# A change to a kernel

A Trainium2 kernel in Tile. Each change is traced through the code before it is run; then its result is given, and at the end why.

## The inputs

The reference program's inputs, by name, type and shape:

~~~text
x: float32 [16, 1024, 256]
adj: int32 [1024, 1024]
L0_gnn_W: float32 [256, 256]
L0_gnn_a: float32 [128]
L1_gnn_W: float32 [256, 256]
L1_gnn_a: float32 [512, 1]
L2_gnn_W: float32 [256, 256]
L2_gnn_a: float32 [4, 128]
L3_gnn_W: float32 [256, 256]
L3_gnn_a: float32 [512, 1]
~~~

## The kernel

This version passes the check below.

~~~python
import math
from contextlib import ExitStack
import concourse.bass as bass
import concourse.tile as tile
from concourse import mybir
from concourse._compat import with_exitstack
from concourse.masks import make_identity
F32 = mybir.dt.float32
BF16 = mybir.dt.bfloat16
I32 = mybir.dt.int32
U8 = mybir.dt.uint8
AF = mybir.ActivationFunctionType
ALU = mybir.AluOpType
AX = mybir.AxisListType
PSUM = bass.MemoryType.PSUM
P = 128
EPS = 1e-5
SHIFT = 60.0
EXP_SHIFT = math.exp(SHIFT)
STREAMS = 4
WBUFS = 19
PREPARATION = (0, 0, 1, 2, 3, 3, 4, 4, 5, 5, 5, 5, 6, 6, 7, 7, 8, 9)
LAYERS = [
    (4, 0.2, 0, 0),
    (1, 0.2, 0, 0),
    (4, 0.2, 128, 1),
    (1, 0.01, 0, 1),
]
@with_exitstack
def kernel_body(ctx: ExitStack, tc: tile.TileContext, x, adj, ws, avs, out):
    nc = tc.nc
    B, N, F = x.shape
    C = N // P
    K = F // P
    HALF = C // 2
    const = ctx.enter_context(tc.tile_pool(name="const", bufs=1))
    ident = const.tile([P, P], F32, name="ident")
    make_identity(nc, ident)
    neghalf = const.tile([P, C], F32, name="neghalf")
    nc.gpsimd.memset(neghalf, -0.5)
    half1 = const.tile([P, 1], F32, name="half1")
    nc.gpsimd.memset(half1, 0.5)
    ones = const.tile([P, P], F32, name="ones")
    nc.gpsimd.memset(ones, 1.0)
    masks = [const.tile([P, C, N], U8, name=f"mask{i}") for i in range(2)]
    wx = []
    for l, (H, _, _, _) in enumerate(LAYERS):
        wx.append(const.tile([P, K, F + 2 * H], F32, name=f"wx{l}"))
    nbias = [const.tile([P, 1], F32, name=f"nbias{l}") for l in range(len(LAYERS))]
    rbias = [const.tile([P, 1], F32, name=f"rbias{l}") for l in range(len(LAYERS))]
    with tc.tile_pool(name="wprep", bufs=2) as wp, tc.tile_pool(
        name="wpsum", bufs=2, space=PSUM
    ) as wps:
        for l, (H, slope, hs, _) in enumerate(LAYERS):
            D = F // H
            nc.sync.dma_start(out=wx[l][:, :, 0:F], in_=ws[l].rearrange("(k p) f -> p k f", p=P))
            a_bc = wp.tile([P, 2, H, D], F32, name="a_bc")
            for part in range(2):
                nc.scalar.dma_start(
                    out=a_bc[:, part],
                    in_=bass.AP(tensor=avs[l].tensor, offset=avs[l].offset + part * D,
                                ap=[[0, P], [hs, H], [1, D]]),
                )
            for k in range(K):
                for part in range(2):
                    prod = wp.tile([P, H, D], F32, name="prod")
                    nc.vector.tensor_mul(
                        prod, wx[l][:, k, 0:F].rearrange("p (h d) -> p h d", h=H), a_bc[:, part])
                    nc.vector.tensor_reduce(
                        wx[l][:, k, F + part * H:F + (part + 1) * H], prod, AX.X, ALU.add)
            sq = wp.tile([P, K, H], F32, name="sq")
            wd = wx[l][:, :, F + H:F + 2 * H]
            nc.vector.tensor_tensor(sq, wd, wd, op=ALU.mult)
            pn = wps.tile([P, H], F32, name="pn")
            for k in range(K):
                nc.tensor.matmul(pn, lhsT=ones, rhs=sq[:, k, :], start=(k == 0),
                                 stop=(k == K - 1))
            bound = wp.tile([P, 1], F32, name="bound")
            nc.vector.tensor_reduce(bound, pn, AX.X, ALU.max)
            nc.gpsimd.tensor_tensor(bound, bound, half1, op=ALU.pow)
            nc.vector.tensor_scalar(nbias[l], bound, -16.01 * slope, None, op0=ALU.mult)
            nc.vector.tensor_scalar(rbias[l], bound, -16.01 * (1.0 - slope), SHIFT,
                                    op0=ALU.mult, op1=ALU.add)
    with tc.tile_pool(name="mprep", bufs=2) as mp, tc.tile_pool(
        name="mpsum", bufs=2, space=PSUM
    ) as mps:
        identb = mp.tile([P, P], BF16, name="identb", bufs=1)
        nc.vector.tensor_copy(identb, ident)
        for ic in range(C):
            a_raw = mp.tile([P, N], I32, name="a_raw")
            nc.sync.dma_start(out=a_raw, in_=adj[ic * P:(ic + 1) * P, :])
            sgn = mp.tile([P, N], BF16, name="sgn")
            nc.vector.tensor_scalar(sgn, a_raw, -1.0, 1.0, op0=ALU.max, op1=ALU.min)
            pm = mps.tile([P, C, P], BF16, name="pm")
            for jc in range(C):
                nc.tensor.transpose(pm[:, jc, :], sgn[:, jc * P:(jc + 1) * P], identb)
            for m, op in ((0, ALU.is_gt), (1, ALU.not_equal)):
                nc.vector.tensor_scalar(masks[m][:, :, ic * P:(ic + 1) * P], pm, 0.0, None, op0=op)
    xpool = ctx.enter_context(tc.tile_pool(name="xpool", bufs=STREAMS))
    prep = ctx.enter_context(tc.tile_pool(name="prep", bufs=2))
    small = ctx.enter_context(tc.tile_pool(name="small", bufs=4))
    work = ctx.enter_context(tc.tile_pool(name="work", bufs=2))
    ps_g = ctx.enter_context(tc.tile_pool(name="ps_g", bufs=2, space=PSUM))
    ps_acc = ctx.enter_context(tc.tile_pool(name="ps_acc", bufs=2, space=PSUM))
    dram = ctx.enter_context(tc.tile_pool(name="dram", bufs=4, space=bass.MemoryType.DRAM))
    ps_p = ctx.enter_context(tc.tile_pool(name="ps_p", bufs=2, space=PSUM))
    L = len(LAYERS)
    steps = order_of_steps(B, L)
    xs = {}
    state = [dict() for _ in steps]
    def load(b):
        xs[b] = xpool.tile([P, C, F], F32, name="x")
        nc.sync.dma_start(out=xs[b], in_=x[b].rearrange("(c p) f -> p c f", p=P))
    def preparation(n):
        b, l = steps[n]
        H, slope, _, _ = LAYERS[l]
        D = F // H
        st = state[n]
        def stats(half):
            if half == 0:
                st["mv"] = small.tile([P, C, 2], F32, name="mv")
                st["bn"] = small.tile([P, C, 6], F32, name="bn")
            for c in range(half * HALF, (half + 1) * HALF):
                nc.vector.bn_stats(st["bn"][:, c, :], xs[b][:, c, :])
                nc.vector.bn_aggr(st["mv"][:, c, :], st["bn"][:, c, :])
            if half == 1:
                rstd = st["rstd"] = small.tile([P, C], F32, name="rstd")
                nc.gpsimd.tensor_scalar(rstd, st["mv"][:, :, 1], EPS, None, op0=ALU.add)
                nc.gpsimd.tensor_tensor(rstd, rstd, neghalf, op=ALU.pow)
                shift = st["shift"] = small.tile([P, C], F32, name="shift")
                nc.gpsimd.tensor_tensor(shift, st["mv"][:, :, 0], rstd, op=ALU.mult)
                nc.gpsimd.tensor_scalar(shift, shift, -1.0, None, op0=ALU.mult)
        def normalise(half):
            xn = st["xn", half] = prep.tile([P, HALF, F], F32, name="t4", bufs=3)
            for q in range(HALF):
                c = half * HALF + q
                nc.scalar.activation(xn[:, q, :], xs[b][:, c, :], AF.Identity,
                                     bias=st["shift"][:, c:c + 1], scale=st["rstd"][:, c:c + 1])
        def transpose(half, k):
            if k == 0:
                st["hT", half] = prep.tile([P, K, HALF * P], F32, name="hT")
            pt = ps_p.tile([P, HALF, P], F32, name="pp")
            for q in range(HALF):
                nc.tensor.transpose(pt[:, q, :], st["xn", half][:, q, k * P:(k + 1) * P], ident)
            nc.scalar.activation(st["hT", half][:, k, :], pt.rearrange("p q i -> p (q i)"),
                                 AF.Relu)
        def project(c):
            if c == 0:
                st["whx"] = prep.tile([P, C, H, D + 1], F32, name="whx", bufs=3)
                st["sd"] = small.tile([P, C, 2 * H], F32, name="sd")
            whx = st["whx"]
            half, q = divmod(c, HALF)
            pw = ps_p.tile([P, F + 2 * H], F32, name="pp")
            for k in range(K):
                nc.tensor.matmul(pw, lhsT=st["hT", half][:, k, q * P:(q + 1) * P],
                                 rhs=wx[l][:, k, :], start=(k == 0), stop=(k == K - 1))
            nc.scalar.activation(whx[:, c, :, D], pw[:, F + H:F + 2 * H], AF.Exp, bias=nbias[l],
                                 scale=slope)
            nc.scalar.activation(st["sd"][:, c, :], pw[:, F:F + 2 * H], AF.Copy)
            if H == 1:
                nc.scalar.activation(whx[:, c, 0, 0:D], pw[:, 0:D], AF.Copy,
                                     scale=whx[:, c, 0, D:D + 1])
            else:
                nc.scalar.activation(whx[:, c, :, 0:D],
                                     pw[:, 0:F].rearrange("p (h d) -> p h d", h=H), AF.Copy)
                nc.gpsimd.tensor_tensor(whx[:, c, :, 0:D], whx[:, c, :, 0:D],
                                        whx[:, c, :, D:D + 1].to_broadcast([P, H, D]),
                                        op=ALU.mult)
        def factors():
            sd = st["sd"]
            rcol = st["rcol"] = small.tile([P, C, H], F32, name="rcol")
            nc.scalar.activation(rcol, sd[:, :, H:2 * H], AF.Exp, bias=rbias[l],
                                 scale=1.0 - slope)
            gcol = st["gcol"] = small.tile([P, C, H], F32, name="gcol")
            nc.scalar.activation(gcol, sd[:, :, 0:H], AF.Exp, bias=rbias[l],
                                 scale=-(1.0 - slope))
            nc.gpsimd.tensor_scalar(gcol, gcol, EXP_SHIFT, None, op0=ALU.min)
        def rows():
            pt = ps_p.tile([C * H, P], F32, name="pp")
            nc.tensor.transpose(pt, st["gcol"].rearrange("p c h -> p (c h)"), ident)
            gT = small.tile([C * H, P], F32, name="gT", bufs=2)
            nc.scalar.activation(gT, pt, AF.Copy)
            st["grow"] = dram.tile([H, C, P], F32, name="grow")
            nc.sync.dma_start(out=st["grow"].rearrange("h c i -> c h i"), in_=gT)
        out = [lambda: stats(0), lambda: stats(1), lambda: normalise(0), lambda: normalise(1)]
        for half in range(2):
            out += [lambda half=half, k=k: transpose(half, k) for k in range(K)]
            out += [lambda c=c: project(c) for c in range(half * HALF, (half + 1) * HALF)]
        return list(zip(PREPARATION, out + [factors, rows], strict=True))
    def fetch(n, h):
        gs = state[n]["gs", h] = work.tile([P, N], F32, name="gs", bufs=2)
        nc.sync.dma_start(out=gs, in_=state[n]["grow"][h].rearrange("c i -> (c i)")
                          .partition_broadcast(P))
    def broadcast(n, h):
        g = state[n]["g", h] = ps_g.tile([P, N], F32, name="g")
        nc.scalar.activation(g, state[n]["gs", h], AF.Copy)
    def weights(n, h, jc):
        w = state[n]["w", h, jc] = work.tile([P, N], F32, name="w", bufs=WBUFS)
        nc.vector.scalar_tensor_tensor(w, state[n]["g", h], state[n]["rcol"][:, jc, h:h + 1],
                                       masks[LAYERS[steps[n][1]][3]][:, jc, :],
                                       op0=ALU.max, op1=ALU.mult)
    def aggregate(n, h, i0, per):
        H = LAYERS[steps[n][1]][0]
        D = F // H
        st = state[n]
        if h == 0 and i0 == 0:
            st["y"] = work.tile([P, C, H, D + 1], F32, name="y")
        acc = ps_acc.tile([P, per, D + 1], F32, name="acc")
        cols = P // 2 if H > 1 else P
        for q in range(per):
            for jc in range(C):
                for o in range((i0 + q) * P, (i0 + q + 1) * P, cols):
                    nc.tensor.matmul(acc[o % P:o % P + cols, q, :],
                                     lhsT=st["w", h, jc][:, o:o + cols],
                                     rhs=st["whx"][:, jc, h, :], start=(jc == 0),
                                     stop=(jc == C - 1))
        nc.scalar.activation(st["y"][:, i0:i0 + per, h, :], acc, AF.Copy)
    def finish(n):
        b, l = steps[n]
        H = LAYERS[l][0]
        D = F // H
        st = state[n]
        def views(half):
            s = slice(half * HALF, (half + 1) * HALF)
            return (xs[b][:, s, :].rearrange("p c (h d) -> p (c h) d", h=H),
                    st["y"][:, s, :, 0:D].rearrange("p c h d -> p (c h) d"),
                    st["r"][:, s, :].rearrange("p c h -> p (c h)"))
        def divide():
            st["r"] = small.tile([P, C, H], F32, name="r")
            nc.vector.reciprocal(st["r"], st["y"][:, :, :, D])
        def scaled(half):
            xh, yh, r = views(half)
            nc.gpsimd.tensor_tensor(yh, yh, r[:, :, None].to_broadcast([P, HALF * H, D]),
                                    op=ALU.mult)
            if l < L - 1:
                e = st["e", half] = prep.tile([P, HALF * H, D], F32, name="t4", bufs=3)
                nc.gpsimd.tensor_scalar(e, yh, 0.0, -3.0e38, op0=ALU.min, op1=ALU.max)
        def exponential(half):
            if l < L - 1:
                nc.scalar.activation(st["e", half], st["e", half], AF.Exp)
        def add(half):
            xh, yh, r = views(half)
            if l < L - 1:
                e = st["e", half]
                nc.vector.scalar_tensor_tensor(e, e, -1.0, yh, op0=ALU.add, op1=ALU.max)
                nc.gpsimd.tensor_add(xh, xh, e)
                return
            nc.vector.scalar_tensor_tensor(xh, yh, 0.0, xh, op0=ALU.max, op1=ALU.add)
            nc.sync.dma_start(
                out=out[b, half * HALF * P:(half + 1) * HALF * P, :].rearrange(
                    "(c p) f -> p c f", p=P), in_=xs[b][:, half * HALF:(half + 1) * HALF, :])
            if half == 1 and b + STREAMS < B:
                load(b + STREAMS)
        return [(0, divide), (0, lambda: scaled(0)), (1, lambda: scaled(1)),
                (1, lambda: exponential(0)), (2, lambda: exponential(1)),
                (2, lambda: add(0)), (3, lambda: add(1))]
    def groups(n):
        if LAYERS[steps[n][1]][0] == 1:
            return [(0, i, 1) for i in range(C)]
        return [(h, i, HALF) for h in range(LAYERS[steps[n][1]][0]) for i in (0, HALF)]
    tiles = [(n, h, jc) for n, (b, l) in enumerate(steps) for h in range(LAYERS[l][0])
             for jc in range(C)]
    place = {t: i for i, t in enumerate(tiles)}
    done = {"tiles": 0, "g": 0, "gs": 0, "free": 0, "prepared": 0, "wanted": 0}
    agenda = []
    def prepare(upto):
        while agenda and (agenda[0][0] <= upto or agenda[0][1] < done["wanted"]):
            _, n, piece, last = agenda.pop(0)
            piece()
            if last:
                done["prepared"] = n + 1
                fetch_heads()
    def plan(n, at):
        new = preparation(n)
        agenda.extend((at + k, n, piece, i == len(new) - 1) for i, (k, piece) in enumerate(new))
        agenda.sort(key=lambda a: a[:2])
    def fetch_heads():
        while done["gs"] < min(done["g"] + 2 * C, len(tiles)):
            n, h, _ = tiles[done["gs"]]
            if n >= done["prepared"]:
                break
            fetch(n, h)
            done["gs"] += C
    def emit_tiles(upto, must=False):
        while done["tiles"] < min(upto, len(tiles)):
            i = done["tiles"]
            while done["g"] <= min(i + C // 2, len(tiles) - 1):
                n, h, _ = tiles[done["g"]]
                if n >= done["prepared"]:
                    if i < done["g"] or not must:
                        break
                    done["wanted"] = n + 1
                    prepare(-1)
                broadcast(n, h)
                done["g"] += C
                fetch_heads()
            if i >= done["g"]:
                return
            weights(*tiles[i])
            done["tiles"] += 1
    for b in range(STREAMS):
        load(b)
    ready_at = [-1] * len(steps)
    last = {}
    for n, (b, l) in enumerate(steps):
        ready_at[n] = last.get(b % STREAMS, -9)
        last[b % STREAMS] = n
    for n in range(2):
        plan(n, -99)
        prepare(0)
    ending = []
    with tc.manual_schedule():
        for n in range(len(steps)):
            for k, (h, i0, per) in enumerate(groups(n)):
                if n + 2 < len(steps) and k == (0 if ready_at[n + 2] < n - 1 else 4):
                    plan(n + 2, 8 * n + k)
                emit_tiles(place[n, h, C - 1] + 1, must=True)
                aggregate(n, h, i0, per)
                if i0 + per == C:
                    done["free"] = place[n, h, C - 1] + 1
                while ending and ending[0][0] <= k:
                    ending.pop(0)[1]()
                prepare(8 * n + k)
                ahead = 4 if per > 1 else 2
                emit_tiles(min(done["tiles"] + ahead, done["free"] + WBUFS))
            for _, piece in ending:
                piece()
            ending = finish(n)
        for _, piece in ending:
            piece()
def order_of_steps(B, L):
    depth = B // STREAMS * L
    one = [[(k // L * STREAMS + s, k % L) for k in range(depth)] for s in range(STREAMS)]
    at = [0] * STREAMS
    turns = [0, 1, 2, 0, 3, 2] + [0, 1, 2, 3] * depth
    steps = []
    for s in turns:
        if at[s] < depth:
            steps.append(one[s][at[s]])
            at[s] += 1
    return steps
_OUT = ((16, 1024, 256), "float32")
def kernel(**inputs):
    import numpy as np
    import concourse.bacc as bacc
    from concourse.bass_utils import run_bass_kernel_spmd
    nc = bacc.Bacc("TRN2", target_bir_lowering=False, num_devices=1)
    arrays, aps = {}, {}
    for name, a in inputs.items():
        a = np.ascontiguousarray(a)
        arrays[f"in_{name}"] = a
        aps[name] = nc.dram_tensor(f"in_{name}", a.shape, mybir.dt.from_np(a.dtype),
                                   kind="ExternalInput").ap()
    out = nc.dram_tensor("out_0", _OUT[0], mybir.dt.from_np(np.dtype(_OUT[1])),
                         kind="ExternalOutput").ap()
    with tile.TileContext(nc) as tc:
        kernel_body(tc, aps["x"], aps["adj"], [aps[f"L{l}_gnn_W"] for l in range(4)],
                         [aps[f"L{l}_gnn_a"] for l in range(4)], out)
    r = run_bass_kernel_spmd(nc, [arrays], core_ids=[0])
    return r.results[0]["out_0"]
~~~

## The check

Each version is built for the chip and then run in the instruction-level simulator with its race detector on. The run must end, and the outputs must be finite and agree with the reference within bounds. A version can fail by a data race, a semaphore race, a deadlock, NaN or inf, wrong values, a read of memory that it has not written, or a refusal by the build. The simulator fills memory that was never written with NaN and refuses most reads of bytes that still belong to an earlier tile. Tile gives a tile its slot at its first write; tiles of one tag take their slots in the order in which the code first writes them, while other ready work may be reordered; a deadlock over slots is found when the kernel is built. The race detector takes semaphore waits and drains, with what follows from them, as order. Queue order serves between TensorE's matmuls and transposes, except in the row-tile case below; on another engine it does not order a compute instruction's write after an earlier compute instruction's read, whatever the distance. It also counts as data races, when nothing orders them, two engines on one PSUM bank and 32-partition quadrant, reads included; two matmuls from different row tiles of one tiling mode into one bank and quadrant; and two Pool instructions in which different Q7 cores both read or both write the same 16 partitions, the cores being counted from each operand's start partition. A wait on an engine's compute instruction covers its earlier compute instructions. Most reads of SBUF or PSUM bytes last written under another tensor's name are refused, padding included.

## Change 1, to the kernel above

~~~diff
--- before.py
+++ after.py
@@ -18,8 +18,11 @@
 SHIFT = 60.0
 EXP_SHIFT = math.exp(SHIFT)
 STREAMS = 4
-WBUFS = 19
-PREPARATION = (0, 0, 1, 2, 3, 3, 4, 4, 5, 5, 5, 5, 6, 6, 7, 7, 8, 9)
+WBUFS = 17
+PREPARATION = {
+    1: (0, (0, 0, 2, 3, 4, 4, 5, 5, 6, 6, 6, 6, 7, 7, 8, 8, 9, 10, 10, 12)),
+    4: (-4, (0, 0, 2, 3, 4, 4, 7, 7, 7, 7, 7, 7, 9, 9, 9, 9, 10, 11, 11, 13)),
+}
 LAYERS = [
     (4, 0.2, 0, 0),
     (1, 0.2, 0, 0),
@@ -96,7 +99,7 @@
                 nc.tensor.transpose(pm[:, jc, :], sgn[:, jc * P:(jc + 1) * P], identb)
             for m, op in ((0, ALU.is_gt), (1, ALU.not_equal)):
                 nc.vector.tensor_scalar(masks[m][:, :, ic * P:(ic + 1) * P], pm, 0.0, None, op0=op)
-    xpool = ctx.enter_context(tc.tile_pool(name="xpool", bufs=STREAMS))
+    xpool = ctx.enter_context(tc.tile_pool(name="xpool", bufs=STREAMS + 1))
     prep = ctx.enter_context(tc.tile_pool(name="prep", bufs=2))
     small = ctx.enter_context(tc.tile_pool(name="small", bufs=4))
     work = ctx.enter_context(tc.tile_pool(name="work", bufs=2))
@@ -109,7 +112,6 @@
     xs = {}
     state = [dict() for _ in steps]
     def load(b):
-        xs[b] = xpool.tile([P, C, F], F32, name="x")
         nc.sync.dma_start(out=xs[b], in_=x[b].rearrange("(c p) f -> p c f", p=P))
     def preparation(n):
         b, l = steps[n]
@@ -131,7 +133,7 @@
                 nc.gpsimd.tensor_tensor(shift, st["mv"][:, :, 0], rstd, op=ALU.mult)
                 nc.gpsimd.tensor_scalar(shift, shift, -1.0, None, op0=ALU.mult)
         def normalise(half):
-            xn = st["xn", half] = prep.tile([P, HALF, F], F32, name="t4", bufs=3)
+            xn = st["xn", half] = prep.tile([P, HALF, F], F32, name="xn")
             for q in range(HALF):
                 c = half * HALF + q
                 nc.scalar.activation(xn[:, q, :], xs[b][:, c, :], AF.Identity,
@@ -186,19 +188,31 @@
         for half in range(2):
             out += [lambda half=half, k=k: transpose(half, k) for k in range(K)]
             out += [lambda c=c: project(c) for c in range(half * HALF, (half + 1) * HALF)]
-        return list(zip(PREPARATION, out + [factors, rows], strict=True))
+        begin, at = PREPARATION[H]
+        begin = max(begin + 8 * (n - 2), ready[n]) if n > 1 else -99
+        return [(begin + k, piece) for k, piece in
+                zip(at, out + [factors, rows, lambda: fetch_heads(n + 1), lambda: None],
+                    strict=True)]
     def fetch(n, h):
-        gs = state[n]["gs", h] = work.tile([P, N], F32, name="gs", bufs=2)
+        gs = state[n]["gs", h] = work.tile([P, N], F32, name="gs", bufs=1)
         nc.sync.dma_start(out=gs, in_=state[n]["grow"][h].rearrange("c i -> (c i)")
                           .partition_broadcast(P))
     def broadcast(n, h):
         g = state[n]["g", h] = ps_g.tile([P, N], F32, name="g")
         nc.scalar.activation(g, state[n]["gs", h], AF.Copy)
-    def weights(n, h, jc):
-        w = state[n]["w", h, jc] = work.tile([P, N], F32, name="w", bufs=WBUFS)
-        nc.vector.scalar_tensor_tensor(w, state[n]["g", h], state[n]["rcol"][:, jc, h:h + 1],
-                                       masks[LAYERS[steps[n][1]][3]][:, jc, :],
-                                       op0=ALU.max, op1=ALU.mult)
+    def weights(n, h, t):
+        H, _, _, mask = LAYERS[steps[n][1]]
+        st = state[n]
+        w = work.tile([P, N], F32, name="w", bufs=WBUFS)
+        if H > 1:
+            parts = [(t, 0, N)]
+        else:
+            parts = [(t % HALF * 2 + i, t // HALF * (N // 2), N // 2) for i in range(2)]
+        for i, (jc, o, size) in enumerate(parts):
+            st["w", h, jc, o] = w[:, i * size:(i + 1) * size]
+            nc.vector.scalar_tensor_tensor(
+                st["w", h, jc, o], st["g", h][:, o:o + size], st["rcol"][:, jc, h:h + 1],
+                masks[mask][:, jc, o:o + size], op0=ALU.max, op1=ALU.mult)
     def aggregate(n, h, i0, per):
         H = LAYERS[steps[n][1]][0]
         D = F // H
@@ -207,11 +221,12 @@
             st["y"] = work.tile([P, C, H, D + 1], F32, name="y")
         acc = ps_acc.tile([P, per, D + 1], F32, name="acc")
         cols = P // 2 if H > 1 else P
+        origin = 0 if H > 1 else i0 // HALF * (N // 2)
         for q in range(per):
             for jc in range(C):
                 for o in range((i0 + q) * P, (i0 + q + 1) * P, cols):
                     nc.tensor.matmul(acc[o % P:o % P + cols, q, :],
-                                     lhsT=st["w", h, jc][:, o:o + cols],
+                                     lhsT=st["w", h, jc, origin][:, o - origin:o - origin + cols],
                                      rhs=st["whx"][:, jc, h, :], start=(jc == 0),
                                      stop=(jc == C - 1))
         nc.scalar.activation(st["y"][:, i0:i0 + per, h, :], acc, AF.Copy)
@@ -233,7 +248,7 @@
             nc.gpsimd.tensor_tensor(yh, yh, r[:, :, None].to_broadcast([P, HALF * H, D]),
                                     op=ALU.mult)
             if l < L - 1:
-                e = st["e", half] = prep.tile([P, HALF * H, D], F32, name="t4", bufs=3)
+                e = st["e", half] = prep.tile([P, HALF * H, D], F32, name="e")
                 nc.gpsimd.tensor_scalar(e, yh, 0.0, -3.0e38, op0=ALU.min, op1=ALU.max)
         def exponential(half):
             if l < L - 1:
@@ -246,38 +261,42 @@
                 nc.gpsimd.tensor_add(xh, xh, e)
                 return
             nc.vector.scalar_tensor_tensor(xh, yh, 0.0, xh, op0=ALU.max, op1=ALU.add)
+        def store(half):
             nc.sync.dma_start(
                 out=out[b, half * HALF * P:(half + 1) * HALF * P, :].rearrange(
                     "(c p) f -> p c f", p=P), in_=xs[b][:, half * HALF:(half + 1) * HALF, :])
-            if half == 1 and b + STREAMS < B:
-                load(b + STREAMS)
+            after = by_last.index(b) + STREAMS + 1
+            if half == 1 and after < B:
+                allocate(after)
+                load(by_last[after])
         return [(0, divide), (0, lambda: scaled(0)), (1, lambda: scaled(1)),
                 (1, lambda: exponential(0)), (2, lambda: exponential(1)),
-                (2, lambda: add(0)), (3, lambda: add(1))]
+                (2, lambda: add(0)), (3, lambda: add(1))] + (
+                    [(4, lambda: store(0)), (5, lambda: store(1))] if l == L - 1 else [])
     def groups(n):
         if LAYERS[steps[n][1]][0] == 1:
             return [(0, i, 1) for i in range(C)]
         return [(h, i, HALF) for h in range(LAYERS[steps[n][1]][0]) for i in (0, HALF)]
-    tiles = [(n, h, jc) for n, (b, l) in enumerate(steps) for h in range(LAYERS[l][0])
-             for jc in range(C)]
+    tiles = [(n, h, t) for n, (b, l) in enumerate(steps) for h in range(LAYERS[l][0])
+             for t in range(C)]
     place = {t: i for i, t in enumerate(tiles)}
-    done = {"tiles": 0, "g": 0, "gs": 0, "free": 0, "prepared": 0, "wanted": 0}
+    done = {"tiles": 0, "g": 0, "gs": 0, "rows": 0, "free": 0, "prepared": 0}
     agenda = []
     def prepare(upto):
-        while agenda and (agenda[0][0] <= upto or agenda[0][1] < done["wanted"]):
+        while agenda and agenda[0][0] <= upto:
             _, n, piece, last = agenda.pop(0)
             piece()
             if last:
                 done["prepared"] = n + 1
-                fetch_heads()
-    def plan(n, at):
+    def plan(n):
         new = preparation(n)
-        agenda.extend((at + k, n, piece, i == len(new) - 1) for i, (k, piece) in enumerate(new))
+        agenda.extend((at, n, piece, i == len(new) - 1) for i, (at, piece) in enumerate(new))
         agenda.sort(key=lambda a: a[:2])
-    def fetch_heads():
-        while done["gs"] < min(done["g"] + 2 * C, len(tiles)):
+    def fetch_heads(below=0):
+        done["rows"] = max(done["rows"], below)
+        while done["gs"] < min(done["g"] + C, len(tiles)):
             n, h, _ = tiles[done["gs"]]
-            if n >= done["prepared"]:
+            if n >= done["rows"]:
                 break
             fetch(n, h)
             done["gs"] += C
@@ -289,8 +308,7 @@
                 if n >= done["prepared"]:
                     if i < done["g"] or not must:
                         break
-                    done["wanted"] = n + 1
-                    prepare(-1)
+                    prepare(max(a[0] for a in agenda if a[1] == n))
                 broadcast(n, h)
                 done["g"] += C
                 fetch_heads()
@@ -298,26 +316,39 @@
                 return
             weights(*tiles[i])
             done["tiles"] += 1
+    first, last, ready = {}, {}, [0] * len(steps)
+    for n, (b, l) in enumerate(steps):
+        first.setdefault(b, n)
+        ready[n] = 8 * (last[b] + 1) + 4 if b in last else -99
+        last[b] = n
+    by_last = sorted(range(B), key=last.get)
+    def allocate(i):
+        xs[by_last[i]] = xpool.tile([P, C, F], F32, name="x")
+    for i in range(STREAMS + 1):
+        allocate(i)
     for b in range(STREAMS):
         load(b)
-    ready_at = [-1] * len(steps)
-    last = {}
-    for n, (b, l) in enumerate(steps):
-        ready_at[n] = last.get(b % STREAMS, -9)
-        last[b % STREAMS] = n
-    for n in range(2):
-        plan(n, -99)
-        prepare(0)
+    planned = 0
+    def plan_up_to(now):
+        nonlocal planned
+        while planned < len(steps) and (
+                planned < 2 or max(ready[planned], 8 * (planned - 2) - 4) <= now):
+            plan(planned)
+            planned += 1
+    plan_up_to(-99)
+    prepare(0)
     ending = []
     with tc.manual_schedule():
         for n in range(len(steps)):
+            if n == 1:
+                load(by_last[STREAMS])
             for k, (h, i0, per) in enumerate(groups(n)):
-                if n + 2 < len(steps) and k == (0 if ready_at[n + 2] < n - 1 else 4):
-                    plan(n + 2, 8 * n + k)
-                emit_tiles(place[n, h, C - 1] + 1, must=True)
+                plan_up_to(8 * n + k)
+                half = LAYERS[steps[n][1]][0] == 1
+                emit_tiles(place[n, h, HALF - 1 if half and i0 < HALF else C - 1] + 1, must=True)
                 aggregate(n, h, i0, per)
-                if i0 + per == C:
-                    done["free"] = place[n, h, C - 1] + 1
+                if i0 + per == C or (half and i0 + per == HALF):
+                    done["free"] = place[n, h, C - 1 if i0 + per == C else HALF - 1] + 1
                 while ending and ending[0][0] <= k:
                     ending.pop(0)[1]()
                 prepare(8 * n + k)
~~~

### Trace

1. Diff, in order.
- `WBUFS` goes from 19 to 17. `PREPARATION` becomes two tables of 20 times with a start offset.
- `xpool` has `STREAMS + 1` = 5 slots, and `x` tiles are made in `allocate`, apart from `load`.
- Tag `t4` (3 slots) splits into `xn` (2) and `e` (2), the default of `prep`.
- `preparation` returns absolute times and gains `fetch_heads(n + 1)` and an empty last piece. `gs` goes from 2 slots to 1.
- For H = 1, `weights` fills one `w` tile with two half-rows; `aggregate` indexes by `origin`.
- `store` is separate, at times 4 and 5.
- `plan_up_to` plans by `ready`, and `done["free"]` also advances at half a step.

2. SBUF space, per partition.
- Constants: 512 + 32 + 32 + 512 + 16384 (masks) + 8352 (`wx`) + 256 (biases padded to 32) = 26080.
- `xpool`: 40960. `prep`: 8192 + 8192 + 8192 + 24960 = 49536.
- `small`: 3840 + 1024 = 4864. `work`: 4096 + 69632 + 16640 = 90368.
- The sum is 211808. The Trainium skill puts usable SBUF near 208 KiB, that is 212992.
- Before the change: 26080 + 32768 + 45440 + 4864 + 102656 = 211808, so growth is zero.
- PSUM stays at 4 + 2 + 2 = 8 banks.

3. Table lengths. `out` has 4 + 2·(2 + 4) = 16 pieces, plus four, making 20. Both tuples have 20 entries, so `strict=True` is satisfied.

4. Steps. The turns give 0:(0,0), 1:(1,0), 2:(2,0), 3:(0,1), 4:(3,0), 5:(2,1), 6:(0,2), 7:(1,1), 8:(2,2), and so on to 62:(13,3), 63:(15,3). Last steps are 0→10, 2→12, 1→15, 3→17, 4→26, so `by_last` begins 0, 2, 1, 3, 4, 6, 5, 7.

5. Are `x` tiles loaded before use? Tiles for 0, 2, 1, 3, 4 exist before `load(0..3)`, and batch 4 is loaded at n = 1, well before step 14. Batch 0's `store(1)` runs at n = 11, k = 5, and loads batch 6, whose preparation is planned at 8·14 − 4 = 108 (n = 13, k = 4). Batch 5 is loaded at n = 13 and planned at n = 16. At the end, 13 + 5 exceeds 16 and `after < B` stops it. Every load precedes its `stats`.

6. Is `x` read before the residual add is issued? `ready` is 8·(last + 1) + 4, and `add(1)` runs at k = 3 of step last + 1. Step 63 follows 61: ready 500, begin 500, planned at n = 62, k = 4; at 504 the `must` branch drains its pieces. Pieces enter the agenda only after `ready`, so draining early touches no unfinished batch.

7. Half tiles. For t = 0..3, `jc` covers 0..7 at o = 0; t = 4..7 cover o = 512. `aggregate` with i0 < 4 uses origin 0 after tile `HALF - 1` is emitted, and i0 = 4..7 uses 512. The lhsT slice is 0..511 within its view, so the keys and bytes agree. Mask and `g` slices use the same `o`.

8. `gs` with one slot. `fetch_heads` goes at most one head past `done["g"]` and is called after `broadcast`, so the slot's reader is already issued. `rows` is raised by the piece after `rows()`, so `grow` exists.

9. Prologue. Steps 0 and 1 are now planned together and sorted by time and n: `normalise(0)` of 0 and of 1, then `normalise(1)` of both, then transposes. Does a third `xn` with two slots hang? This lies outside `tc.manual_schedule()`, so other ready work can be taken first: both half-0 transposes and their Relus are independent of `normalise(1)` and free the slots. No hang follows here.

10. The same meeting inside `manual_schedule`. Step 3 (H = 1): `ready[3]` = 8·(0 + 1) + 4 = 12, begin = max(8, 12) = 12. Step 4 (H = 4): begin = max(−4 + 16, −99) = 12. `plan_up_to(12)` at n = 1, k = 4 admits 3 (max(12, 4) ≤ 12) and then 4 (max(−99, 12) ≤ 12). Step 2 was begun at −4 and ended at 9, so both `xn` slots are free.

11. Pieces, by `agenda.sort(key=lambda a: a[:2])`:
- Time 14: `normalise(0)` of 3 takes slot X; `normalise(0)` of 4 takes Y.
- Time 15: `normalise(1)` of 3, then `normalise(1)` of 4, on ScalarE.
- Time 16: half-0 transposes of 3 (k = 0, 1), then of 4, each followed by a ScalarE Relu.

`normalise(1)` of 3 needs a third slot. X comes free only after both transposes of 3, issued a slot of time later. TensorE may reach them, since `pp` has two free slots.

12. Does `normalise(1)` of 4 then get through? It needs Y (X has gone to step 3's half 1, whose transposes come later still). Y needs step 4's transposes. Those need a `pp` slot, and both are held by step 3's transposes until their Relus. The Relus stand behind `normalise(1)` of 4 on ScalarE. The circle closes: ScalarE waits on TensorE, and TensorE on a Relu queued behind the waiter. The Trainium skill says ScalarE's queue is strict FIFO.

13. Could the scheduler move the Relus ahead? The block is `with tc.manual_schedule():`, whose inside is not printed. The old timings fit written order exactly: `t4` had `e0`, `e1` and one `xn` in its three slots, with half-1 transposes at the same time but ahead of the next `normalise(0)`. `done["free"] + WBUFS` likewise limits issue to freed slots. These fit an order kept as written.

14. Other meetings. Steps 6 and 7: `xn` of 6 is used to time 43, where its transposes sort before `normalise(1)` of 7. Step 8 begins at 52, after 46. `e` is made at k = 0, 1 and released at 2, 3, so two slots suffice. Only steps 3 and 4 collide.

15. Weighing. Space, keys, loads and residual order close. The unresolved fault is the slot cycle over `xn` and `pp` at time 15, certain if the block keeps written order and absent if ScalarE work may be reordered there. The forecast is a deadlock over slots, found when the kernel is built.

Verdict before the run: it deadlocks (chance of passing: 27 in 100).

### Result

The version deadlocked.

~~~text
DeadlockException: Deadlock detected!
Tile gs_2063 (needed by I-2064, InstDMACopy from kernel.py::198) is waiting for a slot of tag 'gs' (without tag= or offset=, a tile's tag is its name) of pool 'work' (bufs=1); all of that tag's slots are held by gs_1891.
Tile pp_2159 (needed by I-2160, InstMatmult from kernel.py::146) is waiting for a slot of tag 'pp' (without tag= or offset=, a tile's tag is its name) of pool 'ps_p' (bufs=2); all of that tag's slots are held by pp_2146, pp_2152.
Tile xn_2056 (needed by I-2057, InstActivation from kernel.py::139) is waiting for a slot of tag 'xn' (without tag= or offset=, a tile's tag is its name) of pool 'prep' (bufs=2); all of that tag's slots are held by xn_1972, xn_2051.
If the tiles on a line above must be live at the same time, raise bufs= for their tag or give some of them another tag.
  line 387, in kernel: with tile.TileContext(nc) as tc:
~~~

## Trying a fix

Steps 11 and 12 found this fault. `xn_2056` is `normalise(1)` of step 4; `xn_1972` and `xn_2051` hold both slots. `pp_2159` waits behind `pp_2146` and `pp_2152`; `gs_2063` follows. The repair is to issue step 3's Relus before it; a third `xn` slot by itself overruns SBUF.

~~~diff
--- before.py
+++ after.py
@@ -21,6 +21,6 @@
 WBUFS = 17
 PREPARATION = {
-    1: (0, (0, 0, 2, 3, 4, 4, 5, 5, 6, 6, 6, 6, 7, 7, 8, 8, 9, 10, 10, 12)),
-    4: (-4, (0, 0, 2, 3, 4, 4, 7, 7, 7, 7, 7, 7, 9, 9, 9, 9, 10, 11, 11, 13)),
+    1: (0, (0, 0, 2, 4, 4, 4, 5, 5, 6, 6, 6, 6, 7, 7, 8, 8, 9, 10, 10, 12)),
+    4: (-4, (0, 0, 2, 4, 4, 4, 7, 7, 7, 7, 7, 7, 9, 9, 9, 9, 10, 11, 11, 13)),
 }
 LAYERS = [
~~~

At time 16 the sort now gives step 3 its `normalise(1)`, both transposes and both Relus before step 4's `normalise(1)`. TensorE can free one `xn` slot, then the Relus free `pp` for step 4. Space is unchanged. Steps 6 and 7, and the later pairs four times apart, still free a slot first. The remaining risk is another slot cycle or a race that the early deadlock hid; it seems the smaller likelihood. Chance of passing: 82 in 100.

The patched version passed the check.

The pass confirms that step 3's Relus now precede step 4's `normalise(1)`. The patch cures the fault and no later slot cycle or race stopped the check; it was not run on a chip. It gives up the one-time lead of `normalise(1)` over the half-0 transposes in every step, though only steps 3 and 4 collided. Delaying step 4's `begin` is another place. Neither row of the table was tested alone.

## Why change 1 failed

A tile waits while all slots of its tag are held, so where an engine keeps its written order, as here inside `tc.manual_schedule()`, what frees a slot may neither be, nor wait on, work written behind the waiter on that engine. The message gives the first half, ScalarE's order the second. Before the change `plan(n + 2, 8 * n + k)` planned steps 3 and 4 at 12 and 16, and `t4` had three slots, shared with `e`.

On a chip. The build stops while the instructions are being ordered, so no program exists and nothing reaches a chip.

The trace in hindsight. The forecast was right. Steps 10 to 12 decided it, and they hold. One number in step 2 is false, without effect: it pads the biases to 32 bytes but not `wx1` and `wx3`, whose 2064 bytes pad to 2080. The constants come to 26112 and both sums to 211840, still equal and still under 212992. Step 13 rested on `manual_schedule`, whose inside is not printed; the deadlock and the patched version's pass both fit its reading that written order is kept. Step 9's prologue lies outside that block. The message of change 1 names none of its `xn` tiles, which fits step 9; the patched version's pass does not test that order, since the patch also moves `normalise(1)` there.

To carry over. When a change replaces one-step-at-a-time planning with computed start times, compute the first few start times and check that, inside `tc.manual_schedule()`, steps whose preparations overlap do not need more slots of a shared tag than exist while the releasing instructions are written behind the waiter on the same engine, or wait on ones that are.
